# A change to a kernel

A Trainium2 kernel in raw Bass. Each change is traced through the code before it is run; then its result is given, and at the end why.

## The inputs

The reference program's inputs, by name, type and shape:

~~~text
x: float32 [1024, 512]
src: int32 [16384]
dst: int32 [16384]
edge_weight: float32 [16384]
L0_gnn_W: float32 [512, 512]
L0_gnn_bias: float32 [512]
L0_ffn_Wg: float32 [64, 512]
L0_ffn_bg: float32 [64]
L0_ffn_gamma: float32 [64, 512]
L0_ffn_beta: float32 [64, 512]
L0_ffn_W1: float32 [64, 512, 256]
L0_ffn_b1: float32 [64, 256]
L0_ffn_W3: float32 [64, 512, 256]
L0_ffn_b3: float32 [64, 256]
L0_ffn_W2: float32 [64, 256, 512]
L0_ffn_b2: float32 [64, 512]
L0_ffn_gs: float32 [512]
L0_ffn_bs: float32 [512]
L0_ffn_Ws1: float32 [512, 32]
L0_ffn_bs1: float32 [32]
L0_ffn_Ws3: float32 [512, 32]
L0_ffn_bs3: float32 [32]
L0_ffn_Ws2: float32 [32, 512]
L0_ffn_bs2: float32 [512]
~~~

## The kernel

This version passes the check below. Parts that the changes do not touch are left out, as marked.

~~~python
import numpy as np
import concourse.bass as bass
from concourse import mybir
from contextlib import ExitStack
N, D = 1024, 512
EDGES = 16384
EXPERTS, HID, HS = 64, 256, 32
EPS = 1e-5
P = 128
NB = N // P
DC = D // P
HC = HID // P
TILES = EDGES // P
WIN = 16
QUAD = 4
CAP = 80
ROUNDS = -(-N // CAP)
LIST = ROUNDS * CAP
# ... lines 19 to 24 stand in the diff
    f32, i32, u32 = mybir.dt.float32, mybir.dt.int32, mybir.dt.uint32
    ALU = mybir.AluOpType
    ACT = mybir.ActivationFunctionType
    AX = mybir.AxisListType.X
    ds = bass.ds
    ctx = ExitStack()
    with ctx:
        def sb(name, shape, dt=f32):
            return ctx.enter_context(nc.sbuf_tensor(name, shape, dt))
        def sem(name):
            return ctx.enter_context(nc.semaphore(name))
        nx_rows = nc.dram_tensor("nx_rows", (N, D), f32).ap()
        slots = nc.dram_tensor("slots", (EXPERTS * LIST, REC), f32).ap()
        y_rows = nc.dram_tensor("y_rows", (2 * N, D), f32).ap()
        w13 = sb("w13", [P, RING, 2, DC, HID])
        w2 = sb("w2", [P, RING, HC, D])
        X = sb("X", [P, NB, D])
        A = sb("A", [P, (N + WIN) * 8])
        HW = sb("HW", [P, NB, D])
        GW = sb("GW", [P, DC, D])
        osl = sb("osl", [P, 2, 8, P])
        M = sb("M", [P, 2, QUAD, P])
        xh = sb("xh", [P, 2, D])
        xhT = sb("xhT", [P, 2, DC, P])
        AT = sb("AT", [P, 2, NB, P])
        eT = sb("eT", [P, 3, P])
        wrow = sb("wrow", [1, 2 * P])
        wbase = wrow[:, P:2 * P].bitcast(i32)
        rounds_sb = sb("rounds_sb", [1, 2], i32)
        ident = sb("ident", [P, P])
        ones = sb("ones", [P, P])
        iota = sb("iota", [P, P])
        tokcol = sb("tokcol", [P, 1])
        eps_c = sb("eps_c", [P, 1])
        mhalf = sb("mhalf", [P, 1])
        stats = sb("stats", [P, 6 * NB])
# ... lines 61 to 65 left out
        R = sb("R", [P, DC, P])
        bc = sb("bc", [P, P])
        rowWg = sb("rowWg", [P, EXPERTS])
        gs4 = sb("gs4", [P, 2, DC])
        small = sb("small", [P, 256])
        raw_wg, raw_g, raw_b = AT[0:64, 0, 0:4, :], AT[0:64, 0, 4:8, :], AT[0:64, 1, 0:4, :]
        raw_b13 = AT[0:64, 1, 4:8, :]
        edge_src, edge_dst = xhT[:, 0, 0, :].bitcast(i32), xhT[:, 0, 1, :].bitcast(i32)
        edge_w = xhT[:, 0, 2, :]
        d8 = xhT[:, 0, 3, :].bitcast(i32)
        shi = xhT[:, 1, 0, :].bitcast(i32)
# ... lines 77 to 84 stand in the diff
        route_buf = osl[:, :, :, :].rearrange("p a b c -> p (a b c)")
        xt = route_buf[:, 0:512]
        nx = [route_buf[:, 512:1024], xh[:, 0, :]]
        tmp = route_buf[:, 1024:1536]
        nxT = [xhT[:, i, :, :] for i in range(2)]
# ... lines 90 to 116 stand in the diff
        mv2 = small[:, 16:32].rearrange("p (s a) -> p s a", a=2)
        ve1, r1, nm1 = small[:, 32:40], small[:, 40:48], small[:, 48:56]
        ve2, r2, nm2, s2 = small[:, 56:64], small[:, 64:72], small[:, 72:80], small[:, 80:88]
# ... lines 120 to 137 stand in the diff
        x_in = [sem(f"x_in{i}") for i in range(4)]
        late_in = sem("late_in")
        consts = sem("consts")
        sentinel_out = sem("sentinel_out")
        dve_chain = sem("dve_chain")
# ... lines 143 to 146 left out
        edges_ready = sem("edges_ready")
# ... lines 148 to 150 left out
        wsb_ready = sem("wsb_ready")
        sums_done = sem("sums_done")
        stats_ready = sem("stats_ready")
        std_ready = sem("std_ready")
        xh_ready = sem("xh_ready")
        xhT_ps = sem("xhT_ps")
# ... lines 157 to 163 stand in the diff
        a_chain = sem("a_chain")
        win_chain = sem("win_chain")
# ... lines 166 to 176 left out
        stack_ready, rank_ps, stackT_ready, rank_read = (sem(s) for s in (
            "stack_ready", "rank_ps", "stackT_ready", "rank_read"))
        z_ps, z_added = sem("z_ps"), sem("z_added")
        rec_ready = sem("rec_ready")
        rec_out = [sem(f"rec_out{i}") for i in range(2)]
        count_ready, count_ps = sem("count_ready"), sem("count_ps")
        tokens_ready = sem("tokens_ready")
        xg_clear = sem("xg_clear")
        w_in = [sem(f"w_in{i}") for i in range(RING)]
# ... lines 186 to 195 stand in the diff
        held = sem("held")
        def hold(engine):
            engine.sem_inc(held, 1)
# ... lines 199 to 202 left out
        @block.sync
        def _(sp):
# ... lines 205 to 214 stand in the diff
            sp.dma_start(raw_b13[:, 0:2, :], b1.rearrange(v3, c=HC)).then_inc(raw_in, 16)
            sp.dma_start(raw_b13[:, 2:4, :], b3.rearrange(v3, c=HC)).then_inc(raw_in, 16)
            sp.dma_start(gs4[:, 0, :], gs.rearrange("(p c) -> p c", c=DC)).then_inc(small_in, 16)
            sp.dma_start(gs4[:, 1, :], bs.rearrange("(p c) -> p c", c=DC)).then_inc(small_in, 16)
            sp.dma_start(bc[:, 0:64], bg.partition_broadcast(P)).then_inc(small_in, 16)
            sp.dma_start(bc[:, 64:96], bs1.partition_broadcast(P)).then_inc(small_in, 16)
# ... lines 221 to 226 stand in the diff
                sp.dma_start(w13[:, u, 0, :, :].rearrange("p c h -> p (c h)"), W1v[e]).then_inc(w_in[u], 16)
                sp.dma_start(w13[:, u, 1, :, :].rearrange("p c h -> p (c h)"), W3v[e]).then_inc(w_in[u], 16)
# ... lines 229 to 244 left out
            with sp.Fori(0, R2) as r:
# ... lines 246 to 253 left out
                with sp.If(r + 1 < R2):
                    for u in range(RING):
# ... lines 256 to 264 stand in the diff
            for s in range(NB):
                sp.wait_ge(fin_ready, s + 1)
                sp.dma_start(out[s * P:(s + 1) * P, :], X[:, s, :]).then_inc(out_done, 16)
            sp.wait_ge(out_done, 16 * NB)
        @block.gpsimd
        def _(pool):
# ... lines 271 to 273 left out
            g.affine_select(out=ident[:, :], in_=ones[:, :], pattern=[[-1, P]], compare_op=ALU.is_equal,
                            fill=0.0, base=0, channel_multiplier=1).then_inc(consts, 1)
            g.iota(iota[:, :], pattern=[[1, P]], base=0, channel_multiplier=0,
                   allow_small_or_imprecise_dtypes=True).then_inc(consts, 1)
            g.iota(tokcol[:, :], pattern=[[1, 1]], base=0, channel_multiplier=1,
# ... lines 279 to 299 stand in the diff
                ins.then_inc(pool_chain, 1)
                pool.wait_ge(pool_chain, pool_n[0])
            def scatter_records(s):
                pool.wait_ge(rec_ready, s + 1)
# ... lines 304 to 311 stand in the diff
            for s in range(NB + 2):
# ... lines 313 to 321 left out
                if s < NB:
                    pool.wait_ge(mv2_ready, s + 1)
                    link(g.tensor_scalar(ve2[:, c], mv2[:, s, 1:2], EPS, None, ALU.add))
                    link(g.tensor_tensor(r2[:, c], ve2[:, c], mhalf[:, :], ALU.pow))
                    link(g.tensor_tensor(s2[:, c], ve2[:, c], r2[:, c], ALU.mult))
# ... lines 327 to 335 stand in the diff
            R2 = pool.value_load(rounds_sb[0:1, 1:2], min_val=1, max_val=ROUNDS)
            def gather(col, b):
                g.indirect_dma_start(xg[b], None, nx_rows, bass.IndirectOffsetOnAxis(ap=idx_g[:, col:col + 1], axis=0),
                                     bounds_check=N - 1, oob_is_err=False).then_inc(xg_in[b], 16)
# ... lines 340 to 374 stand in the diff
                group(0, True, False)
# ... lines 376 to 383 stand in the diff
            a.memzero(A[:, :]).then_inc(a_chain, 1)
            act.wait_ge(raw_transposed, 1)
            a.copy(R[:, :, 0:64], bank[2][:, 0:256].rearrange("p (c e) -> p c e", c=DC)).then_inc(raw_evac, 1)
            a.copy(gT[:, :, :].rearrange("p c e -> p (c e)"), bank[2][:, 256:512]).then_inc(raw_evac, 1)
            act.wait_ge(raw_transposed, 2)
            a.copy(bT[:, :, :].rearrange("p c e -> p (c e)"), bank[3][:, 0:256]).then_inc(raw_evac, 1)
# ... lines 390 to 402 stand in the diff
            at_half(0)
# ... lines 404 to 427 left out
            with act.Fori(0, R2) as r:
                def group(g, first):
                    base = r * EXPERTS + g * RING
                    def silu(u):
                        act.wait_ge(h_ps, base + u + 1)
                        for m in range(HC):
                            ins = a.activation(sl[u % 2][:, m, :], bank[2 + u % 2][:, m * CAP:(m + 1) * CAP], ACT.Silu,
                                               bias=b13T[:, 0, m, ds(g * RING + u, 1)])
# ... lines 436 to 444 stand in the diff
                        if u:
# ... lines 446 to 452 left out
        def _(dve):
            v = nc.vector
            chain = [0]
            def link(ins):
# ... lines 457 to 473 stand in the diff
            link(v.tensor_copy(eT[:, :, :].rearrange("p a t -> p (a t)"), bank[0][:, 0:3 * P]))
            link(v.tensor_copy(wrow[:, :], bank[1][0:1, 0:2 * P]))
            link(v.tensor_reduce(rounds_sb[0:1, 0:1], wrow[:, P:2 * P], AX, ALU.max))
            v.tensor_copy(wbase, wrow[:, 0:P]).then_inc(edges_ready, 1)
# ... lines 478 to 500 stand in the diff
            R1 = dve.value_load(rounds_sb[0:1, 0:1], min_val=1, max_val=N // WIN)
            def sum_pair(r, j, with_x):
                if with_x:
                    for u in range(2):
                        b = j * 2 + u
                        v.tensor_scalar(xh[:, u, :], X[:, ds(b, 1), :].rearrange("p a n -> p (a n)"),
                                        mv[:, ds(b, 1), 0], rstd[:, ds(b, 1)],
# ... lines 508 to 531 stand in the diff
            with dve.If(more > 1):
                with dve.Fori(1, R1) as r:
                    w = dve.snap(r * 3)
                    v.tensor_scalar(eT[:, 0, :], eT[:, 0, :], float(P), None, ALU.subtract).then_inc(win_chain, 1)
                    v.tensor_scalar(wrow[:, 0:P], wrow[:, 0:P], float(P), None, ALU.add).then_inc(win_chain, 1)
                    dve.wait_ge(win_chain, w - 1)
                    v.tensor_scalar(wbase, wrow[:, 0:P], float(8 * N), None, ALU.min).then_inc(win_chain, 1)
                    dve.wait_ge(win_chain, w)
                    hold(dve)
                    with dve.Fori(0, NB // 2) as j:
# ... lines 542 to 550 stand in the diff
            def relu_add(s):
# ... lines 552 to 555 left out
                v.scalar_tensor_tensor(X[:, s, :], tmp, 0.0, X[:, s, :], ALU.max, ALU.add).then_inc(x1_ready, 1)
                dve.wait_ge(x1_ready, s + 1)
                link(v.bn_stats(st6, X[:, s, :]))
# ... lines 559 to 612 stand in the diff
                    relu_add(s)
                if 2 <= s < NB + 2:
                    rank(s - 2)
                    if s == NB + 1:
# ... lines 617 to 621 left out
                        v.tensor_copy(rounds_sb[0:1, 1:2], nround).then_inc(tokens_ready, 1)
                if s < NB:
                    dve.wait_ge(xt_ready, s + 1)
                    link(v.bn_stats(st6, xt))
                    v.bn_aggr(mv2[:, s, :], st6).then_inc(mv2_ready, 1)
            dve.wait_ge(tokens_ready, 1)
            R2 = dve.value_load(rounds_sb[0:1, 1:2], min_val=1, max_val=ROUNDS)
            with dve.Fori(0, R2) as r:
                dve.wait_ge(list_ps, r + 1)
                v.tensor_copy(TOK, bank[6][0:CAP, 0:64])
                v.tensor_copy(DROW, bank[6][0:CAP, 64:128])
                v.tensor_copy(CW, bank[6][0:CAP, 128:192]).then_inc(list_ready, 1)
                def rows(gi, u, count):
                    dve.wait_ge(xe_ps, count)
                    b = u % 2
                    for c in range(DC):
                        e = gi * RING + u
                        ins = v.tensor_scalar(xe[b][:, c, :], bank[b][:, c * CAP:(c + 1) * CAP], gT[:, c, ds(e, 1)],
                                              bT[:, c, ds(e, 1)], ALU.mult, ALU.add)
                    ins.then_inc(xe_ready, 1)
                rows(0, 0, r * EXPERTS + 1)
                def group(gi, last):
                    base = r * EXPERTS + gi * RING
                    for u in range(RING):
# ... lines 646 to 648 left out
                        for m in range(HC):
                            ins = v.scalar_tensor_tensor(hT[u % 2][:, m, :], bank[4 + u % 2][:, m * CAP:(m + 1) * CAP],
                                                         b13T[:, 1, m, ds(gi * RING + u, 1)], sl[u % 2][:, m, :],
                                                         ALU.add, ALU.mult)
                        ins.then_inc(hT_ready, 1)
# ... lines 654 to 661 stand in the diff
                v.tensor_tensor(X[:, s, :], X[:, s, :], yfin[:, s, 1, :], ALU.add).then_inc(fin_ready, 1)
        @block.tensor
        def _(pe):
# ... lines 665 to 682 left out
                ins = t.transpose(bank[3][:, 256 + 64 * c:320 + 64 * c], raw_b13[:, c, :], id64)
# ... lines 684 to 689 stand in the diff
                ins = t.matmul(bank[1][:, 320:384], ones[:, :], Wsb[:, c, :], start=(c == 0), stop=(c == DC - 1))
            ins.then_inc(sums_done, 1)
            pe.wait_ge(edges_ready, 1)
            R1 = pe.value_load(rounds_sb[0:1, 0:1], min_val=1, max_val=N // WIN)
            pe.wait_ge(gw_in, 16)
            def pair(r, j, with_x):
                half = pe.snap((r * (NB // 2) + j) * 4)
                quad = pe.snap(half * 2)
                for u in range(2):
                    if with_x:
                        pe.wait_ge(xh_ready, j * 2 + u + 1)
                        for c in range(DC):
                            ins = t.transpose(bank[4 + u][:, c * P:(c + 1) * P], xh[:, u, c:c + DC * (P - 1) + 1:DC], ident[:, :])
                        ins.then_inc(xhT_ps, 1)
# ... lines 704 to 709 stand in the diff
                                           M[:, q % 2, k, :], start=True, stop=True)
                        ins.then_inc(quad_done[q % 2], 1)
                    if with_x:
                        pe.wait_ge(xhT_ready, j * 2 + u + 1)
                        for c in range(DC):
                            ins = t.matmul(bank[6 + u][:, :], xhT[:, u, c, :], GW[:, c, :], start=(c == 0), stop=(c == DC - 1))
                        ins.then_inc(hw_ps, 1)
# ... lines 717 to 787 left out
            with pe.Fori(0, R2) as r:
                pe.wait_ge(list_in, (r + 1) * 16)
                hold(pe)
                for a in range(3):
# ... lines 792 to 805 stand in the diff
                        pe.wait_ge(xe_ready, base + u + 1)
# ... lines 807 to 812 left out
                    def down(u):
                        pe.wait_ge(hT_ready, base + u + 1)
                        for m in range(HC):
                            ins = t.matmul(bank[6 + u % 2][0:CAP, :], hT[u % 2][:, m, :], w2[:, u, m, :],
                                           start=(m == 0), stop=(m == HC - 1))
# ... lines 818 to 824 stand in the diff
                    down(RING - 1)
# ... lines 826 to 847 left out
~~~

## The check

Each version is built for the chip and then run in the instruction-level simulator with its race detector on. The run must end, and the outputs must be finite and agree with the reference within bounds. A version can fail by a data race, a semaphore race, a deadlock, NaN or inf, wrong values, a read of memory that it has not written, or a refusal by the build. The simulator fills memory that was never written with NaN and refuses most reads of bytes that still belong to an earlier tile.

## Change 1, to the kernel above

~~~diff
--- before.py
+++ after.py
@@ -19,6 +19,8 @@
 REC = 4
 RING = 8
 GROUPS = EXPERTS // RING
+XG, AHEAD = 8, 6
+YS = 4
 NOWHERE = 60000.0
 def moe_gnn(nc, x, src, dst, ew, W, bias, Wg, bg, gamma, beta, W1, b1, W3, b3, W2, b2,
             gs, bs, Ws1, bs1, Ws3, bs3, Ws2, bs2, out):
@@ -77,8 +79,8 @@
         slo = xhT[:, 1, 1, :].bitcast(i32)
         key = xhT[:, 1, 2, :]
         slof = xhT[:, 1, 3, :]
-        Ws = xh[:, 0, 0:4 * 64].rearrange("p (c n) -> p c n", c=DC)
-        Wsb = xh[:, 0, 4 * 64:8 * 64].rearrange("p (c n) -> p c n", c=DC)
+        Ws = HW[:, NB - 1, 0:4 * 64].rearrange("p (c n) -> p c n", c=DC)
+        Wsb = HW[:, NB - 1, 4 * 64:8 * 64].rearrange("p (c n) -> p c n", c=DC)
         sentinel = HW[:, 0:5, :].rearrange("p b d -> p (b d)")[:, 0:EXPERTS * LIST * REC // P]
         biasB = M[:, 0, :, :].rearrange("p a b -> p (a b)")
         stackB = M[0:97, 1, :, :].rearrange("p a b -> p (a b)")
@@ -90,27 +92,35 @@
         vr = route_buf[:, 1536:1664]
         er = route_buf[:, 1664:1760]
         sg = route_buf[:, 1760:1856]
-        oh = [[GW[:, 0, 128 * i + 64 * k:128 * i + 64 * k + 64] for k in range(2)] for i in range(2)]
+        oh = [GW[:, 0, 128 * i:128 * i + 128].rearrange("p (k e) -> p k e", k=2) for i in range(2)]
         Mk = [GW[:, 1, 64 * i:64 * i + 64] for i in range(2)]
         C = GW[:, 1, 128:192]
         tb = GW[:, 1, 192:256]
         junk = GW[:, 1, 256:320]
         hsig = GW[:, 1, 320:352]
+        slot = GW[:, 1, 352:352 + 2 * NB].bitcast(i32).rearrange("p (s k) -> p s k", k=2)
+        weighted = GW[:, 1, 384:448]
         stack = [GW[:, 2, 128 * i:128 * i + 97] for i in range(2)]
         before = GW[:, 0, 256:384]
         stackT = [GW[0:97, 3, 128 * i:128 * i + 128] for i in range(2)]
         late = A[:, :]
-        xg = [late[0:CAP, 512 * i:512 * i + 512] for i in range(2)]
-        xe = [late[:, 1024 + 320 * i:1344 + 320 * i].rearrange("p (c t) -> p c t", c=DC) for i in range(2)]
-        sl = [late[:, 1664 + 160 * i:1824 + 160 * i].rearrange("p (m t) -> p m t", m=HC) for i in range(2)]
-        hT = [late[:, 1984 + 160 * i:2144 + 160 * i].rearrange("p (m t) -> p m t", m=HC) for i in range(2)]
-        ysb = [late[0:CAP, 2304 + 512 * i:2816 + 512 * i] for i in range(2)]
-        L = late[0:EXPERTS, 3328:3328 + CAP * REC]
-        TOK = late[0:CAP, 3648:3648 + 64].bitcast(i32)
-        DROW = late[0:CAP, 3712:3712 + 64].bitcast(i32)
-        CW = late[0:CAP, 3776:3776 + 64]
-        idx_g = late[0:CAP, 3840:3840 + 10].bitcast(i32)
-        idx_s = late[0:CAP, 3856:3856 + 8].bitcast(i32)
+        xg = [late[0:CAP, 512 * i:512 * i + 512] for i in range(XG)]
+        o = 512 * XG
+        ysb = [late[0:CAP, o + 512 * i:o + 512 * i + 512] for i in range(YS)]
+        o += 512 * YS
+        xe = [late[:, o + 320 * i:o + 320 * i + 320].rearrange("p (c t) -> p c t", c=DC) for i in range(2)]
+        o += 640
+        sl = [late[:, o + 160 * i:o + 160 * i + 160].rearrange("p (m t) -> p m t", m=HC) for i in range(2)]
+        o += 320
+        hT = [late[:, o + 160 * i:o + 160 * i + 160].rearrange("p (m t) -> p m t", m=HC) for i in range(2)]
+        o += 320
+        L = late[0:EXPERTS, o:o + CAP * REC]
+        o += CAP * REC
+        TOK = late[0:CAP, o:o + 64].bitcast(i32)
+        DROW = late[0:CAP, o + 64:o + 128].bitcast(i32)
+        CW = late[0:CAP, o + 128:o + 192]
+        idx_g = late[0:CAP, o + 192:o + 192 + RING + AHEAD].bitcast(i32)
+        idx_s = late[0:CAP, o + 208:o + 208 + RING].bitcast(i32)
         yfin = w13[:, 0:4, :, :, :].rearrange("p r a c h -> p (r a c h)").rearrange(
             "p (s k d) -> p s k d", s=NB, k=2)
         mv1 = small[:, 0:16].rearrange("p (s a) -> p s a", a=2)
@@ -120,18 +130,16 @@
         m8, i8 = small[:, 88:96], small[:, 96:104].bitcast(u32)
         idf = [small[:, 104 + 2 * i:106 + 2 * i] for i in range(2)]
         ssum, rsum = small[:, 108:109], small[:, 109:110]
-        cw = [small[:, 110 + 2 * i:112 + 2 * i] for i in range(2)]
         pos = small[:, 114:116]
-        slot = [small[:, 116 + 2 * i:118 + 2 * i].bitcast(i32) for i in range(2)]
-        rec = [small[:, 120 + 8 * i:128 + 8 * i].rearrange("p (k a) -> p k a", k=2) for i in range(2)]
+        key8, w8 = small[:, 120:128], small[:, 128:136]
+        rec = small[:, 192:192 + NB * 2 * REC].rearrange("p (s k a) -> p s k a", k=2, a=REC)
         mn, mx, nwin = small[:, 136:137], small[:, 137:138], small[:, 138:139]
         spanf, spani = small[:, 139:140], small[:, 140:141].bitcast(i32)
         st6 = small[:, 142:148]
         caps = small[0:1, 150:150 + ROUNDS]
         over = small[0:1, 170:170 + ROUNDS]
         most, nround = small[0:1, 185:186], small[0:1, 186:187]
-        stdv = small[:, 192:200]
-        lo8 = [small[:, 200 + 8 * i:208 + 8 * i] for i in range(2)]
+        stdv = ve2
         bank = [ctx.enter_context(nc.psum_tensor(f"bank{i}", [P, 512], f32)) for i in range(8)]
         edges_in, gw_in, raw_in, small_in, ws_in = (sem(s) for s in (
             "edges_in", "gw_in", "raw_in", "small_in", "ws_in"))
@@ -157,7 +165,7 @@
         xhT_ready = sem("xhT_ready")
         hw_ps = sem("hw_ps")
         hw_ready = sem("hw_ready")
-        lo_copied = sem("lo_copied")
+        key_copied, osl_chain, m_pool = sem("key_copied"), sem("osl_chain"), sem("m_pool")
         osl_ready = sem("osl_ready")
         m_ready = sem("m_ready")
         quad_done = [sem("first_quad_done"), sem("second_quad_done")]
@@ -186,10 +194,10 @@
         list_in, list_ps, list_ready = sem("list_in"), sem("list_ps"), sem("list_ready")
         list_tok = sem("list_tok")
         idx_copied = sem("idx_copied")
-        xg_in = [sem(f"xg_in{i}") for i in range(2)]
+        xg_in = [sem(f"xg_in{i}") for i in range(XG)]
         xe_ps, xe_ready, h_ps, sl_ready, hT_ready, y_ps, y_ready = (sem(s) for s in (
             "xe_ps", "xe_ready", "h_ps", "sl_ready", "hT_ready", "y_ps", "y_ready"))
-        y_out = [sem(f"y_out{i}") for i in range(2)]
+        y_out = [sem(f"y_out{i}") for i in range(YS)]
         fin_in = [sem(f"fin_in{i}") for i in range(NB)]
         fin_ready = sem("fin_ready")
         out_done = sem("out_done")
@@ -205,10 +213,6 @@
             edge_view = [a.rearrange("(t p) -> t p", p=P) for a in (dst, src, ew)]
             for to, a in zip((edge_dst, edge_src, edge_w), edge_view):
                 sp.dma_start(to, a).then_inc(edges_in, 16)
-            xv = x.rearrange("(b p) d -> p b d", p=P)
-            for i in range(4):
-                sp.dma_start(X[:, 2 * i:2 * i + 2, :], xv[:, 2 * i:2 * i + 2, :]).then_inc(x_in[i], 16)
-            sp.dma_start(GW[:, :, :], W.rearrange("(p c) n -> p c n", c=DC)).then_inc(gw_in, 16)
             v3 = "e (c d) -> e c d"
             for to, a in ((raw_wg, Wg), (raw_g, gamma), (raw_b, beta)):
                 sp.dma_start(to, a.rearrange(v3, c=4)).then_inc(raw_in, 16)
@@ -221,6 +225,10 @@
             sp.dma_start(bc[:, 96:128], bs3.partition_broadcast(P)).then_inc(small_in, 16)
             sp.dma_start(Ws[:, :, 0:32], Ws1.rearrange("(p c) n -> p c n", c=DC)).then_inc(ws_in, 16)
             sp.dma_start(Ws[:, :, 32:64], Ws3.rearrange("(p c) n -> p c n", c=DC)).then_inc(ws_in, 16)
+            xv = x.rearrange("(b p) d -> p b d", p=P)
+            for i in range(4):
+                sp.dma_start(X[:, 2 * i:2 * i + 2, :], xv[:, 2 * i:2 * i + 2, :]).then_inc(x_in[i], 16)
+            sp.dma_start(GW[:, :, :], W.rearrange("(p c) n -> p c n", c=DC)).then_inc(gw_in, 16)
             sp.wait_ge(consts, 6)
             sp.dma_start(slots.rearrange("(p n) r -> p (n r)", p=P), sentinel).then_inc(sentinel_out, 16)
             def load_expert(e, u):
@@ -256,9 +264,9 @@
                         used = sp.snap(r * EXPERTS + (EXPERTS - RING + u + 1))
                         sp.wait_ge(y_ps, used)
                         load_expert(u, u)
-            last = sp.snap(R2 * (16 * EXPERTS // 2))
+            last = sp.snap(R2 * (16 * EXPERTS // YS))
             yv = y_rows.rearrange("(k s p) d -> s p k d", k=2, p=P)
-            for i in range(2):
+            for i in range(YS):
                 sp.wait_ge(y_out[i], last)
             for s in range(NB):
                 sp.dma_start(yfin[:, s, :, :], yv[s]).then_inc(fin_in[s], 16)
@@ -279,21 +287,44 @@
                    allow_small_or_imprecise_dtypes=True).then_inc(consts, 1)
             g.memset(mhalf[:, :], -0.5).then_inc(consts, 1)
             g.memset(sentinel, NOWHERE).then_inc(consts, 1)
-            pool.wait_ge(consts, 6)
+            g.memset(rec, 0.0).then_inc(consts, 1)
+            pool.wait_ge(consts, 7)
+            g.iota(rec[:, :, :, 0], pattern=[[P, NB], [0, 2]], base=0, channel_multiplier=1,
+                   allow_small_or_imprecise_dtypes=True).then_inc(consts, 1)
+            g.iota(rec[:, :, :, 1], pattern=[[P, NB], [N, 2]], base=0, channel_multiplier=1,
+                   allow_small_or_imprecise_dtypes=True).then_inc(consts, 1)
+            pool.wait_ge(small_in, 80)
+            pool.wait_ge(ws_in, 32)
+            for c in range(DC):
+                g.tensor_scalar(R[:, c, 64:128], Ws[:, c, :], gs4[:, 0, c:c + 1], None, ALU.mult)
+                ins = g.tensor_scalar(Wsb[:, c, :], Ws[:, c, :], gs4[:, 1, c:c + 1], None, ALU.mult)
+            ins.then_inc(wsb_ready, 1)
             pool.wait_ge(edges_ready, 1)
             R1 = pool.value_load(rounds_sb[0:1, 0:1], min_val=1, max_val=N // WIN)
-            with pool.Fori(0, R1) as r:
-                with pool.Fori(0, NB // 2) as j:
-                    for h in range(4):
-                        at = (r * (NB // 2) + j) * 4 + h
-                        g.tensor_copy(lo8[h % 2], eT[:, 1, ds(j * 32 + 8 * h, 8)]).then_inc(lo_copied, 1)
-                        pool.wait_ge(lo_copied, at + 1)
+            def pair(r, j, first):
+                half = (r * (NB // 2) + j) * 4
+                for h in range(4):
+                    g.tensor_copy(key8, eT[:, 0, ds(j * 32 + 8 * h, 8)]).then_inc(key_copied, 1)
+                    g.tensor_copy(w8, eT[:, 2, ds(j * 32 + 8 * h, 8)]).then_inc(key_copied, 1)
+                    pool.wait_ge(key_copied, (half + (h + 1)) * 2)
+                    for q in (2 * h, 2 * h + 1):
+                        if not first or q >= 2:
+                            pool.wait_ge(quad_done[q % 2], half + q // 2)
                         hold(pool)
-                        for k in range(8):
-                            ins = g.tensor_scalar(osl[:, h % 2, k, :], iota[:, :], lo8[h % 2][:, k:k + 1], None, ALU.is_equal)
-                        ins.then_inc(osl_ready, 1)
-                        pool.wait_ge(a_chain, at * 8 + 1)
-                        hold(pool)
+                        for k in range(QUAD - 1):
+                            t = (q % 2) * QUAD + k
+                            ins = g.tensor_scalar(M[:, q % 2, k, :], iota[:, :], key8[:, t:t + 1], w8[:, t:t + 1],
+                                                  ALU.is_equal, ALU.mult)
+                        ins.then_inc(m_pool, 1)
+            pair(0, 0, True)
+            with pool.Fori(1, NB // 2) as j:
+                pair(0, j, False)
+            with pool.If(R1 > 1):
+                with pool.Fori(1, R1) as r:
+                    pool.wait_ge(win_chain, r * 3)
+                    hold(pool)
+                    with pool.Fori(0, NB // 2) as j:
+                        pair(r, j, False)
             pool_n = [0]
             def link(ins):
                 pool_n[0] += 1
@@ -304,8 +335,8 @@
                 if s == 0:
                     pool.wait_ge(sentinel_out, 16)
                 for k in range(2):
-                    g.indirect_dma_start(slots, bass.IndirectOffsetOnAxis(ap=slot[s % 2][:, k:k + 1], axis=0),
-                                         rec[s % 2][:, k, :], None).then_inc(rec_out[s % 2], 16)
+                    g.indirect_dma_start(slots, bass.IndirectOffsetOnAxis(ap=slot[:, s, k:k + 1], axis=0),
+                                         rec[:, s, k, :], None).then_inc(rec_out[s % 2], 16)
             pool.wait_ge(edges_ready, 3)
             link(g.affine_select(out=before, in_=ones[:, :], pattern=[[1, P]], compare_op=ALU.is_gt,
                                  fill=0.0, base=0, channel_multiplier=-1))
@@ -327,9 +358,8 @@
                     link(g.tensor_tensor(nm2[:, c], mv2[:, s, 0:1], r2[:, c], ALU.mult))
                     g.tensor_scalar(nm2[:, c], nm2[:, c], -1.0, None, ALU.mult).then_inc(r2_ready, 1)
             pool.wait_ge(at_ps, 2 * NB)
-            g.memset(xg[0], 0.0).then_inc(xg_clear, 1)
-            g.memset(xg[1], 0.0).then_inc(xg_clear, 1)
-            pool.wait_ge(xg_clear, 2)
+            g.memset(late[0:CAP, 0:512 * XG], 0.0).then_inc(xg_clear, 1)
+            pool.wait_ge(xg_clear, 1)
             pool.wait_ge(nx_out[0], 16 * NB // 2)
             pool.wait_ge(nx_out[1], 16 * NB // 2)
             pool.wait_ge(tokens_ready, 1)
@@ -340,35 +370,36 @@
             def scatter(u, count):
                 pool.wait_ge(y_ready, count)
                 hold(pool)
-                g.indirect_dma_start(y_rows, bass.IndirectOffsetOnAxis(ap=idx_s[:, u:u + 1], axis=0), ysb[u % 2], None,
-                                     bounds_check=2 * N - 1, oob_is_err=False).then_inc(y_out[u % 2], 16)
+                g.indirect_dma_start(y_rows, bass.IndirectOffsetOnAxis(ap=idx_s[:, u:u + 1], axis=0), ysb[u % YS], None,
+                                     bounds_check=2 * N - 1, oob_is_err=False).then_inc(y_out[u % YS], 16)
             with pool.Fori(0, R2) as r:
                 pool.wait_ge(list_ready, r + 1)
                 hold(pool)
-                g.tensor_copy(idx_g[:, 0:2], TOK[:, 0:2]).then_inc(idx_copied, 1)
+                g.tensor_copy(idx_g[:, 0:AHEAD], TOK[:, 0:AHEAD]).then_inc(idx_copied, 1)
                 pool.wait_ge(idx_copied, r * (2 * GROUPS + 1) + 1)
                 hold(pool)
-                gather(0, 0)
-                gather(1, 1)
+                for u in range(AHEAD):
+                    gather(u, u)
                 def group(gi, first, last):
-                    n = RING if last else RING + 2
+                    n = RING if last else RING + AHEAD
                     base = r * EXPERTS + gi * RING
-                    pool.wait_ge(xg_in[0], (r * (EXPERTS // 2) + gi * (RING // 2) + 1) * 16)
-                    pool.wait_ge(xg_in[1], (r * (EXPERTS // 2) + gi * (RING // 2) + 1) * 16)
+                    for b in range(AHEAD):
+                        pool.wait_ge(xg_in[b], (r * GROUPS + gi + 1) * 16)
                     hold(pool)
                     g.tensor_copy(idx_g[:, 0:n], TOK[:, ds(gi * RING, n)]).then_inc(idx_copied, 1)
                     if not first:
-                        pool.wait_ge(y_out[0], (r * (EXPERTS // 2) + gi * (RING // 2)) * 16)
-                        pool.wait_ge(y_out[1], (r * (EXPERTS // 2) + gi * (RING // 2)) * 16)
+                        for b in range(YS):
+                            pool.wait_ge(y_out[b], (r * (EXPERTS // YS) + gi * (RING // YS)) * 16)
                         hold(pool)
                     g.tensor_copy(idx_s[:, :], DROW[:, ds(gi * RING, RING)]).then_inc(idx_copied, 1)
                     pool.wait_ge(idx_copied, r * (2 * GROUPS + 1) + gi * 2 + 3)
                     hold(pool)
                     for u in range(RING):
-                        if not (last and u >= RING - 2):
-                            pool.wait_ge(xe_ps, base + u + 1)
-                            hold(pool)
-                            gather(u + 2, u % 2)
+                        if not (last and u >= RING - AHEAD):
+                            if not first or u + AHEAD >= XG:
+                                pool.wait_ge(xe_ps, base + (u + AHEAD - XG + 1))
+                                hold(pool)
+                            gather(u + AHEAD, (u + AHEAD) % XG)
                         if u:
                             scatter(u - 1, base + u)
                     scatter(RING - 1, base + RING)
@@ -376,8 +407,8 @@
                 with pool.Fori(1, GROUPS - 1) as gi:
                     group(gi, False, False)
                 group(GROUPS - 1, False, True)
-                for i in range(2):
-                    pool.wait_ge(y_out[i], (r + 1) * (16 * EXPERTS // 2))
+                for b in range(YS):
+                    pool.wait_ge(y_out[b], (r + 1) * (16 * EXPERTS // YS))
         @block.scalar
         def _(act):
             a = nc.scalar
@@ -390,13 +421,44 @@
             a.copy(b13T[:, :, :, :].rearrange("p a m e -> p (a m e)"), bank[3][:, 256:512]).then_inc(raw_evac, 1)
             act.wait_ge(stats_ready, 1)
             a.activation(stdv, mv[:, :, 1], ACT.Sqrt, bias=eps_c[:, :]).then_inc(std_ready, 1)
+            act.wait_ge(edges_ready, 1)
+            R1 = act.value_load(rounds_sb[0:1, 0:1], min_val=1, max_val=N // WIN)
             act.wait_ge(sentinel_out, 16)
-            with act.Fori(0, NB // 2) as j:
-                for u in range(2):
-                    act.wait_ge(xhT_ps, j * 2 + u + 1)
-                    a.copy(xhT[:, u, :, :].rearrange("p c n -> p (c n)"), bank[4 + u][:, :]).then_inc(xhT_ready, 1)
-                    act.wait_ge(hw_ps, j * 2 + u + 1)
-                    a.copy(HW[:, ds(j * 2 + u, 1), :].rearrange("p a n -> p (a n)"), bank[6 + u][:, :]).then_inc(hw_ready, 1)
+            act.wait_ge(sums_done, 1)
+            def one_hots(half, j, h, first):
+                if not first or h >= 2:
+                    act.wait_ge(quad_done[1], half + (h - 1))
+                for k in range(8):
+                    ins = a.activation(osl[:, h % 2, k, :], iota[:, :], ACT.Abs, bias=eT[:, 1, ds(j * 32 + 8 * h + k, 1)])
+                ins.then_inc(osl_chain, 1)
+                act.wait_ge(osl_chain, half + (h + 1))
+                a.activation(osl[:, h % 2, :, :], osl[:, h % 2, :, :], ACT.Relu, scale=-1.0, bias=1.0).then_inc(osl_ready, 1)
+            def x_transposed(g, u):
+                act.wait_ge(xhT_ps, g + 1)
+                a.copy(xhT[:, u, :, :].rearrange("p c n -> p (c n)"), bank[4 + u][:, :]).then_inc(xhT_ready, 1)
+            def x_times_w(g, u):
+                act.wait_ge(hw_ps, g + 1)
+                a.copy(HW[:, ds(g, 1), :].rearrange("p a n -> p (a n)"), bank[6 + u][:, :]).then_inc(hw_ready, 1)
+            def pair(j, first):
+                half = j * 4
+                one_hots(half, j, 0, first)
+                if not first:
+                    x_times_w(j * 2 - 1, 1)
+                x_transposed(j * 2, 0)
+                one_hots(half, j, 1, first)
+                one_hots(half, j, 2, first)
+                x_times_w(j * 2, 0)
+                x_transposed(j * 2 + 1, 1)
+                one_hots(half, j, 3, first)
+            pair(0, True)
+            with act.Fori(1, NB // 2) as j:
+                pair(j, False)
+            x_times_w(NB - 1, 1)
+            with act.If(R1 > 1):
+                with act.Fori(1, R1) as r:
+                    with act.Fori(0, NB // 2) as j:
+                        for h in range(4):
+                            one_hots((r * (NB // 2) + j) * 4, j, h, False)
             def at_half(s):
                 act.wait_ge(at_ps, 2 * s + 1)
                 a.copy(AT[:, s % 2, 0:4, :].rearrange("p k n -> p (k n)"), bank[2 * (s % 2)][:, :]).then_inc(at_act, 1)
@@ -436,9 +498,9 @@
                         ins.then_inc(sl_ready, 1)
                     def result(u):
                         act.wait_ge(y_ps, base + u + 1)
-                        if not first or u >= 2:
-                            act.wait_ge(y_out[u % 2], (r * (EXPERTS // 2) + g * (RING // 2) + u // 2) * 16)
-                        a.activation(ysb[u % 2], bank[6 + u % 2][0:CAP, :], ACT.Copy,
+                        if not first or u >= YS:
+                            act.wait_ge(y_out[u % YS], (r * (EXPERTS // YS) + g * (RING // YS) + u // YS) * 16)
+                        a.activation(ysb[u % YS], bank[6 + u % 2][0:CAP, :], ACT.Copy,
                                      scale=CW[:, ds(g * RING + u, 1)]).then_inc(y_ready, 1)
                     for u in range(RING):
                         silu(u)
@@ -457,17 +519,28 @@
                 chain[0] += 1
                 ins.then_inc(dve_chain, 1)
                 dve.wait_ge(dve_chain, chain[0])
+            def mark(ins):
+                chain[0] += 1
+                ins.then_inc(dve_chain, 1)
+                return chain[0]
+            def need(*marks):
+                dve.wait_ge(dve_chain, max(marks))
             link(v.memset(eps_c[:, :], EPS))
             dve.wait_ge(edges_in, 48)
-            link(v.tensor_scalar(d8, edge_dst, 3, None, ALU.arith_shift_left))
-            link(v.tensor_scalar(shi, edge_src, 7, None, ALU.arith_shift_right))
-            link(v.tensor_scalar(slo, edge_src, P - 1, None, ALU.bitwise_and))
-            link(v.tensor_tensor(key, d8, shi, ALU.add))
-            link(v.tensor_copy(slof, slo))
-            link(v.tensor_reduce(mn, d8, AX, ALU.min))
-            link(v.tensor_reduce(mx, d8, AX, ALU.max))
-            link(v.tensor_scalar(key, key, mn, None, ALU.subtract))
-            link(v.tensor_tensor(spani, mx, mn, ALU.subtract))
+            c_d8 = mark(v.tensor_scalar(d8, edge_dst, 3, None, ALU.arith_shift_left))
+            c_hi = mark(v.tensor_scalar(shi, edge_src, 7, None, ALU.arith_shift_right))
+            c_lo = mark(v.tensor_scalar(slo, edge_src, P - 1, None, ALU.bitwise_and))
+            need(c_d8)
+            mark(v.tensor_reduce(mn, d8, AX, ALU.min))
+            c_mx = mark(v.tensor_reduce(mx, d8, AX, ALU.max))
+            need(c_hi)
+            c_key = mark(v.tensor_tensor(key, d8, shi, ALU.add))
+            need(c_lo, c_mx)
+            mark(v.tensor_scalar(slof, slo, -1.0, None, ALU.mult))
+            c_sp = mark(v.tensor_tensor(spani, mx, mn, ALU.subtract))
+            need(c_key)
+            mark(v.tensor_scalar(key, key, mn, None, ALU.subtract))
+            need(c_sp)
             link(v.tensor_scalar(spani, spani, 7, None, ALU.arith_shift_right))
             v.tensor_scalar(nwin, spani, 1.0, None, ALU.add).then_inc(edge_prepped, 1)
             dve.wait_ge(edges_transposed, 1)
@@ -478,23 +551,11 @@
             for b in range(NB):
                 if b % 2 == 0:
                     dve.wait_ge(x_in[b // 2], 16)
-                link(v.bn_stats(stats[:, 6 * b:6 * b + 6], X[:, b, :]))
+                c_st = mark(v.bn_stats(stats[:, 6 * b:6 * b + 6], X[:, b, :]))
+            need(c_st)
+            for b in range(NB):
                 ins = v.bn_aggr(mv[:, b, :], stats[:, 6 * b:6 * b + 6])
-                if b < NB - 1:
-                    link(ins)
-                else:
-                    ins.then_inc(stats_ready, 1)
-            dve.wait_ge(small_in, 80)
-            dve.wait_ge(ws_in, 32)
-            for c in range(DC):
-                link(v.tensor_scalar(R[:, c, 64:128], Ws[:, c, :], gs4[:, 0, c:c + 1], None, ALU.mult))
-                ins = v.tensor_scalar(Wsb[:, c, :], Ws[:, c, :], gs4[:, 1, c:c + 1], None, ALU.mult)
-                if c < DC - 1:
-                    link(ins)
-            ins.then_inc(wsb_ready, 1)
-            dve.wait_ge(sums_done, 1)
-            link(v.tensor_copy(rowWg[:, :], bank[1][:, 256:320]))
-            link(v.tensor_tensor(bc[:, 64:128], bc[:, 64:128], bank[1][:, 320:384], ALU.add))
+            ins.then_inc(stats_ready, 1)
             dve.wait_ge(std_ready, 1)
             link(v.reciprocal(rstd[:, :], stdv))
             dve.wait_ge(edges_ready, 1)
@@ -508,24 +569,25 @@
                                         ALU.subtract, ALU.mult).then_inc(xh_ready, 1)
                 done = dve.snap((r * (NB // 2) + j) * 4)
                 added = dve.snap(done * (2 * QUAD))
-                def sums(q):
-                    dve.wait_ge(quad_done[q % 2], done + (q // 2 + 1))
+                def bases(q):
                     _, at = nc.values_load_multi_w_load_instructions(
                         wbase[0:1, ds(j * 32 + QUAD * q, QUAD)], engines=[mybir.EngineType.DVE],
                         min_val=0, max_val=8 * N, skip_runtime_bounds_check_because="DVE bounded them by min and the keys are >= 0")
+                    return at
+                def sums(q, at):
+                    dve.wait_ge(quad_done[q % 2], done + (q // 2 + 1))
                     for k in range(QUAD):
                         to = A[:, ds(at[k], P)]
                         dve.wait_ge(a_chain, added + (QUAD * q + k + 1))
                         v.tensor_tensor(to, to, bank[2 + q % 2][:, k * P:(k + 1) * P], ALU.add).then_inc(a_chain, 1)
                 for q in range(8):
-                    for k in range(QUAD):
-                        t = j * 32 + QUAD * q + k
-                        ins = v.tensor_scalar(M[:, q % 2, k, :], iota[:, :], eT[:, 0, ds(t, 1)], eT[:, 2, ds(t, 1)],
-                                              ALU.is_equal, ALU.mult)
-                    ins.then_inc(m_ready, 1)
+                    t, k = j * 32 + (QUAD * q + QUAD - 1), QUAD - 1
+                    v.tensor_scalar(M[:, q % 2, k, :], iota[:, :], eT[:, 0, ds(t, 1)], eT[:, 2, ds(t, 1)],
+                                    ALU.is_equal, ALU.mult).then_inc(m_ready, 1)
                     if q:
-                        sums(q - 1)
-                sums(7)
+                        sums(q - 1, at)
+                    at = bases(q)
+                sums(7, at)
             with dve.Fori(0, NB // 2) as j:
                 sum_pair(0, j, True)
             more = dve.snap(R1)
@@ -542,9 +604,14 @@
                         sum_pair(r, j, False)
             dve.wait_ge(a_chain, R1 * TILES + 1)
             dve.wait_ge(hw_ps, NB)
+            dve.wait_ge(sums_done, 1)
+            link(v.tensor_copy(rowWg[:, :], bank[1][:, 256:320]))
+            link(v.tensor_tensor(bc[:, 64:128], bc[:, 64:128], bank[1][:, 320:384], ALU.add))
             v.memset(C, 0.0).then_inc(edges_ready, 1)
             dve.wait_ge(edges_ready, 2)
-            v.memset(junk, 0.0).then_inc(edges_ready, 1)
+            for i in range(2):
+                ins = v.memset(stack[i][:, 96:97], 1.0)
+            ins.then_inc(edges_ready, 1)
             def at_half(s):
                 dve.wait_ge(at_ps, 2 * s + 2)
                 v.tensor_copy(AT[:, s % 2, 4:8, :].rearrange("p k n -> p (k n)"), bank[2 * (s % 2) + 1][:, :]).then_inc(at_dve, 1)
@@ -559,54 +626,58 @@
                 v.bn_aggr(mv1[:, s, :], st6).then_inc(mv1_ready, 1)
             def route(t):
                 i = t % 2
+                cw = rec[:, t, :, 2]
                 dve.wait_ge(route_ps, t + 1)
-                link(v.scalar_tensor_tensor(tb, rowWg[:, :], mv2[:, t, 0:1], bc[:, 0:64], ALU.mult, ALU.add))
+                c_tb = mark(v.scalar_tensor_tensor(tb, rowWg[:, :], mv2[:, t, 0:1], bc[:, 0:64], ALU.mult, ALU.add))
+                mark(v.tensor_tensor(vr[:, 64:128], bank[7][:, 64:128], bc[:, 64:128], ALU.add))
+                need(c_tb)
                 link(v.scalar_tensor_tensor(vr[:, 0:64], bank[7][:, 0:64], s2[:, t:t + 1], tb, ALU.mult, ALU.add))
-                link(v.tensor_tensor(vr[:, 64:128], bank[7][:, 64:128], bc[:, 64:128], ALU.add))
                 v.tensor_scalar(er, vr[:, 0:96], -87.0, None, ALU.max).then_inc(vr_ready, 1)
+                if t >= 1:
+                    add_shared(t - 1)
                 dve.wait_ge(er_ready, t + 1)
                 link(v.tensor_scalar(er, er, 1.0, None, ALU.add))
                 link(v.reciprocal(sg, er))
-                link(v.max(m8, sg[:, 0:64]))
-                link(v.max_index(i8, m8, sg[:, 0:64]))
-                link(v.tensor_copy(idf[i], i8[:, 0:2]))
-                link(v.tensor_tensor(ssum, m8[:, 0:1], m8[:, 1:2], ALU.add))
-                link(v.reciprocal(rsum, ssum))
-                link(v.tensor_scalar(cw[i], m8[:, 0:2], rsum, None, ALU.mult))
-                for k in range(2):
-                    link(v.tensor_scalar(oh[i][k], iota[:, 0:64], idf[i][:, k:k + 1], None, ALU.is_equal))
-                link(v.tensor_scalar(tb, oh[i][0], cw[i][:, 0:1], None, ALU.mult))
-                link(v.scalar_tensor_tensor(stack[i][:, 0:64], oh[i][1], cw[i][:, 1:2], tb, ALU.mult, ALU.add))
-                link(v.tensor_tensor(Mk[i], oh[i][0], oh[i][1], ALU.add))
-                link(v.tensor_tensor(hsig, vr[:, 64:96], sg[:, 64:96], ALU.mult))
-                link(v.tensor_tensor(stack[i][:, 64:96], hsig, vr[:, 96:128], ALU.mult))
-                v.memset(stack[i][:, 96:97], 1.0).then_inc(stack_ready, 1)
+                c_m8 = mark(v.max(m8, sg[:, 0:64]))
+                c_hs = mark(v.tensor_tensor(hsig, vr[:, 64:96], sg[:, 64:96], ALU.mult))
+                need(c_m8)
+                c_i8 = mark(v.max_index(i8, m8, sg[:, 0:64]))
+                c_ss = mark(v.tensor_tensor(ssum, m8[:, 0:1], m8[:, 1:2], ALU.add))
+                need(c_hs, c_i8)
+                c_id = mark(v.tensor_copy(idf[i], i8[:, 0:2]))
+                mark(v.tensor_tensor(stack[i][:, 64:96], hsig, vr[:, 96:128], ALU.mult))
+                need(c_ss, c_id)
+                c_rs = mark(v.reciprocal(rsum, ssum))
+                c_oh = mark(v.tensor_tensor(oh[i], iota[:, 0:64].unsqueeze(1).broadcast_to([P, 2, 64]),
+                                            idf[i].unsqueeze(2).broadcast_to([P, 2, 64]), ALU.is_equal))
+                need(c_rs)
+                c_cw = mark(v.tensor_scalar(cw, m8[:, 0:2], rsum, None, ALU.mult))
+                need(c_oh)
+                mark(v.tensor_tensor(Mk[i], oh[i][:, 0, :], oh[i][:, 1, :], ALU.add))
+                need(c_cw)
+                link(v.tensor_scalar(weighted, oh[i][:, 0, :], rec[:, t, 0, 2:3], None, ALU.mult))
+                v.scalar_tensor_tensor(stack[i][:, 0:64], oh[i][:, 1, :], rec[:, t, 1, 2:3], weighted,
+                                       ALU.mult, ALU.add).then_inc(stack_ready, 1)
             def rank(t):
                 i = t % 2
                 dve.wait_ge(rank_ps, t + 1)
                 v.tensor_copy(stackT[i], bank[7][0:97, 0:P]).then_inc(stackT_ready, 1)
                 for k in range(2):
-                    link(v.tensor_tensor_reduce(out=junk, in0=oh[i][k], in1=bank[7][:, 128:192], scale=1.0, scalar=0.0,
-                                                op0=ALU.mult, op1=ALU.add, accum_out=pos[:, k:k + 1]))
-                if t >= 2:
-                    dve.wait_ge(rec_out[i], 32 * (t // 2))
-                link(v.scalar_tensor_tensor(slot[i], idf[i], float(LIST), pos, ALU.mult, ALU.add))
-                for k in range(2):
-                    link(v.tensor_scalar(rec[i][:, k, 0:1], tokcol[:, :], float(P * t), None, ALU.add))
-                    link(v.tensor_scalar(rec[i][:, k, 1:2], tokcol[:, :], float(P * t + N * k), None, ALU.add))
-                    link(v.tensor_copy(rec[i][:, k, 2:3], cw[i][:, k:k + 1]))
-                    link(v.memset(rec[i][:, k, 3:4], 0.0))
-                v.tensor_tensor(C, C, Mk[i], ALU.add).then_inc(rec_ready, 1)
-                dve.wait_ge(rec_ready, t + 1)
+                    c_pos = mark(v.tensor_tensor_reduce(out=junk if k else tb, in0=oh[i][:, k, :], in1=bank[7][:, 128:192],
+                                                        scale=1.0, scalar=0.0, op0=ALU.mult, op1=ALU.add,
+                                                        accum_out=pos[:, k:k + 1]))
+                mark(v.tensor_tensor(C, C, Mk[i], ALU.add))
+                need(c_pos)
+                v.scalar_tensor_tensor(slot[:, t, :], idf[i], float(LIST), pos, ALU.mult, ALU.add).then_inc(rec_ready, 1)
+            def add_shared(t):
+                dve.wait_ge(z_ps, t + 1)
+                v.tensor_tensor(X[:, t, :], X[:, t, :], bank[6][:, :], ALU.add).then_inc(z_added, 1)
             at_half(0)
             for s in range(NB + 3):
                 if s + 1 < NB:
                     if s >= 1:
                         dve.wait_ge(out_ps, s)
                     at_half(s + 1)
-                if s >= 3:
-                    dve.wait_ge(z_ps, s - 2)
-                    v.tensor_tensor(X[:, s - 3, :], X[:, s - 3, :], bank[6][:, :], ALU.add).then_inc(z_added, 1)
                 if 2 <= s < NB + 2:
                     route(s - 2)
                 if s < NB:
@@ -654,8 +725,8 @@
                 with dve.Fori(0, GROUPS - 1) as gi:
                     group(gi, False)
                 group(GROUPS - 1, True)
-                for i in range(2):
-                    dve.wait_ge(y_out[i], (r + 1) * (16 * EXPERTS // 2))
+                for i in range(YS):
+                    dve.wait_ge(y_out[i], (r + 1) * (16 * EXPERTS // YS))
             for s in range(NB):
                 dve.wait_ge(fin_in[s], 16)
                 link(v.tensor_tensor(X[:, s, :], X[:, s, :], yfin[:, s, 0, :], ALU.add))
@@ -684,6 +755,7 @@
             ins.then_inc(raw_transposed, 1)
             pe.wait_ge(raw_evac, 4)
             pe.wait_ge(wsb_ready, 1)
+            pe.wait_ge(edges_ready, 1)
             for c in range(DC):
                 t.matmul(bank[1][:, 256:320], ones[:, :], R[:, c, 0:64], start=(c == 0), stop=(c == DC - 1))
             for c in range(DC):
@@ -704,6 +776,7 @@
                     for q in range(4 * u, 4 * u + 4):
                         if q % 2 == 0:
                             pe.wait_ge(osl_ready, half + (q // 2 + 1))
+                        pe.wait_ge(m_pool, quad + (q + 1))
                         pe.wait_ge(m_ready, quad + (q + 1))
                         for k in range(QUAD):
                             ins = t.matmul(bank[2 + q % 2][:, k * P:(k + 1) * P], osl[:, (q // 2) % 2, (q % 2) * QUAD + k, :],
@@ -792,14 +865,14 @@
                     ins = t.transpose(bank[6][0:CAP, 64 * a:64 * a + 64], L[:, a:a + REC * (CAP - 1) + 1:REC], ident[0:64, 0:64])
                 ins.then_inc(list_ps, 1)
                 def rows(u, count):
-                    pe.wait_ge(xg_in[u % 2], count * 16)
+                    pe.wait_ge(xg_in[u % XG], count * 16)
                     for c in range(DC):
-                        ins = t.transpose(bank[u % 2][:, c * CAP:(c + 1) * CAP], xg[u % 2][:, c:c + DC * (P - 1) + 1:DC], ident[0:CAP, 0:CAP])
+                        ins = t.transpose(bank[u % 2][:, c * CAP:(c + 1) * CAP], xg[u % XG][:, c:c + DC * (P - 1) + 1:DC], ident[0:CAP, 0:CAP])
                     ins.then_inc(xe_ps, 1)
-                rows(0, r * (EXPERTS // 2) + 1)
+                rows(0, r * GROUPS + 1)
                 def group(gi, last):
                     base = r * EXPERTS + gi * RING
-                    pairs = r * (EXPERTS // 2) + gi * (RING // 2)
+                    turn = r * GROUPS + gi
                     uses = (r * GROUPS + gi + 1) * 48
                     def up(u):
                         pe.wait_ge(w_in[u], uses)
@@ -818,7 +891,7 @@
                         ins.then_inc(y_ps, 1)
                     for u in range(RING):
                         if not (last and u == RING - 1):
-                            rows(u + 1, pairs + ((u + 1) // 2 + 1))
+                            rows(u + 1, turn + ((u + 1) // XG + 1))
                         up(u)
                         if u:
                             down(u - 1)
~~~

### Trace

1. Hunks in order.
- Constants XG=8, AHEAD=6, YS=4.
- `Ws`/`Wsb` move from `xh` to `HW` block 7.
- `oh`, `slot`, `weighted` in GW; ring views in `late` re-laid; `rec` in small 192:256, `key8`/`w8` in 120:136, `stdv = ve2`.
- Semaphores `key_copied`, `osl_chain`, `m_pool` are new; `xg_in` has 8, `y_out` 4.
- SP: x and W loads come later; `last` uses YS.
- Pool: presets `rec`, makes R/Wsb, writes three of four M columns per quad, deeper gathers.
- Scalar: one-hots by Abs/Relu.
- Vector: looser chains, one M column per quad, late `rowWg`, new `route`/`rank`/`add_shared`; the `s >= 3` block goes.
- PE: waits `edges_ready`, `m_pool`; rings modulo XG.

2. Space in `late`. o = 4096, +2048 = 6144, +640 = 6784, +320 = 7104, +320 = 7424, L +320 = 7744. `idx_g` is 7936:7950, `idx_s` 7952:7960; A has (1024+16)*8 = 8320. It fits without overlap.

3. `Ws` in HW block 7. `sentinel` covers 64*1040*4/128 = 2080 columns, blocks 0 to 4. The scalar engine's copy into block 7 comes after `act.wait_ge(sums_done, 1)`, after PE's reads of `Wsb`. PE's sums write bank 1, which Vector reads for `wrow`; the added `pe.wait_ge(edges_ready, 1)` closes that.

4. `consts`. SP waits 6; the seventh increment is the `rec` memset, queued behind the sentinel memset on Pool. A Q7 core reaches an instruction only after its share of the one before, and completion needs all eight cores, so the sixth is complete first. Pool waits 7 before the iotas over `rec`.

5. M with two writers. Pool at q waits `quad_done[q % 2]` at half + q//2: j=0, q=2 wants 1 (q=0 done); j=1, q=0 wants 4; j=3, q=7 wants 15. Each is the previous user of that half of M. Vector writes column 3 at q after `sums(q-2)` has waited on the same quad. PE waits both `m_pool` and `m_ready` at quad+q+1. `key_copied` rises 2 per h and is awaited at (half+h+1)*2. In later windows Pool waits `win_chain` r*3, and Vector changes `eT[:, 0]` only after `sums(7)`, hence after Pool's copies. Ordered.

6. One-hots. `slof` = -slo, so Abs(iota - slo) then Relu(1 - that) gives exactly 1 or 0. The slot of h was last read by odd quad 2(h-2)+1, count half+h-1, which is what the wait says. Could the scalar engine and PE block each other? h=2 needs q1 done, which needs only h=0; `x_times_w(2j)` needs q3, so h=1, issued; `x_transposed(2j+1)` needs PE's u=1 transposes, before q4; h=3 needs q3; the next pair's h=0 needs q5. No cycle.

7. Late read of bank 1. `rowWg` is now copied after the last `a_chain` value, while PE will soon transpose A into banks 0 to 3. What PE waits on before that stands in the left-out lines, so this stays open and carries no verdict.

8. Route and rank. `c_tb`, `c_m8`, `c_i8`, `c_ss`, `c_id`, `c_oh`, `c_cw` each precede their readers with a `need` of an equal or larger mark. `slot` waits for `c_pos`. `rec_ready` follows the `cw` and `slot` writes. C is written after `rank_ps`, and the next `stack_ready` comes later in the queue. How the final count over C is signalled is left out.

9. `add_shared`, by count. Old loop: `for s in range(NB + 3)` with `if s >= 3`, so s = 3..10 adds blocks 0..7 and `z_added` ends at 8. New: `if t >= 1: add_shared(t - 1)` inside `route(t)`, called under `2 <= s < NB + 2`, so t = 0..7. First trip t=0 adds nothing; t=1 adds block 0; t=4 adds block 3; t=7 adds block 6. At s=10, `s + 1 < NB`, `2 <= s < NB + 2` and `s < NB` are all false. Is block 7 added elsewhere? The name `add_shared` exists only in the new text, and left-out lines are old text. Line offsets agree: 559 to 626 is +67, the hunk grows by 4, and 654 to 725 is +71, so nothing is inserted between. `add_shared(NB - 1)` is never issued; `z_added` ends at 7.

10. Consequence. At the least, X block 7 lacks its shared-expert term and the last 128 rows are wrong. Does the run get that far? PE writes `bank[6][0:CAP, ...]` with the list transposes. In the passing code Vector's read of bank 6 for block 7 is at s=10, after `tokens_ready` at s=9, and its only increment is `z_added` to 8. The next Vector increment printed after it is `list_ready`, which itself waits for `list_ps`. So the passing code can order that read before PE's overwrite of bank 6 only by a wait on `z_added` at 8, in PE or in an engine it depends on. The exact line is left out, but without it the passing version would have a bank 6 race. With 7 increments that wait never ends: PE does not reach `list_ps`, Vector stays at `dve.wait_ge(list_ps, r + 1)`, Pool at `list_ready`, and SP never gets its `y_out` counts.

11. Expert rings, briefly. Gather u+6 goes to slot (u+6)%8 and waits `xe_ps` base+u-1, the previous use of the slot: u=2 wants base+1, expert 0 of the group. `xg_in[b]` gains 16 per group. `y_out[u % 4]` counts gi*2 + u//4. These agree.

12. Weighing. The missing eighth `add_shared` is certain on every schedule. It should be met first as a stall on `z_added` before the list transposes, ahead of any comparison of outputs. Wrong values in block 7 are the fallback if no such wait exists; the bank 1 read of step 7 is only possible. The forecast is a deadlock.

Verdict before the run: it deadlocks (chance of passing: 3 in 100).

### Result

The version failed with a data race.

~~~text
RaceCondition: Single-core race (core 0)
WRITE(small) without proper synchronization with prior op READ(small) which is Pool instruction #25, but this WRITE is only synchronized with Pool instructions through #24.
Prior Instruction I-376 :  PL TensorScalarPtr out=[dt.float32@M_set:[[1024, 128], [1, 128]]] in=[dt.float32@iota_set:[[128, 128], [1, 128]], dt.float32@small_set+120:[[256, 128], [1, 1]], dt.float32@small_set+128:[[256, 128], [1, 1]]] op0=AluOpType.is_equal reverse0=False op1=AluOpType.mult reverse1=False apply_transpose=False is_tensor_scalar_addr=False is_scalar_tensor_tensor=False is_tensor_tensor_scan=False negate_second_output=False 
Current Instruction I-383 :  PL TensorCopy out=[dt.float32@small_set+120:[[256, 128], [1, 8]]] in=[dt.float32@eT_set+8:[[384, 128], [1, 8]]]  update:S[key_copied]++1
~~~

## Trying a fix

Pool instruction #25, the READ, is the M product of h=0, q=0, k=0: `small_set+120` and `+128` are `key8` and `w8`. The WRITE, from `eT_set+8`, is the `key8` copy of h=1, which knows Pool only through #24, the h=0 `w8` copy awaited on `key_copied`. The change replaced the alternating `lo8` by one buffer; no wait covers the products before the next copies. Each h ends its reads with two `m_pool` increments, so a repair can await (half + h) * 2 before both copies. A second buffer would need 16 more columns of the crowded `small`. This wait serves window and pair boundaries too. The slip of step 9 is separate but certain: `add_shared(NB - 1)` is missing, so it is issued after the loop.

~~~diff
--- before.py
+++ after.py
@@ -305,4 +305,7 @@
                 half = (r * (NB // 2) + j) * 4
                 for h in range(4):
+                    if not first or h:
+                        pool.wait_ge(m_pool, (half + h) * 2)
+                        hold(pool)
                     g.tensor_copy(key8, eT[:, 0, ds(j * 32 + 8 * h, 8)]).then_inc(key_copied, 1)
                     g.tensor_copy(w8, eT[:, 2, ds(j * 32 + 8 * h, 8)]).then_inc(key_copied, 1)
@@ -696,4 +699,5 @@
                     link(v.bn_stats(st6, xt))
                     v.bn_aggr(mv2[:, s, :], st6).then_inc(mv2_ready, 1)
+            add_shared(NB - 1)
             dve.wait_ge(tokens_ready, 1)
             R2 = dve.value_load(rounds_sb[0:1, 1:2], min_val=1, max_val=ROUNDS)
~~~

At h the earlier halves have issued exactly (half + h) * 2 increments of `m_pool`, all from products already queued on Pool, so the wait ends and covers every read of `key8` and `w8`. The eighth add stands where the old s=10 add stood in Vector order and brings `z_added` to 8. No buffer grows. The open risk is step 7: the late read of bank 1 may race PE's transposes, depending on left-out waits. A pass is more likely than not. Chance of passing: 72 in 100.

The patched version passed the check.

The run confirms that the two edits together suffice for the check; the patched version was not run on a chip. The `m_pool` wait gives the single buffers the order that the checker demands. It gives up starting the next `key8` copies while the last products of the previous half are unfinished. Neither edit ran alone, so what the missing `add_shared(NB - 1)` would have done is not shown. The risk named for bank 1 raised nothing. One sentence of the try is too wide: at the start of a later window the wait on `win_chain` already covered the earlier products, and it was within a window that no wait covered the products of the half just before.

## Why change 1 failed

The rule comes from the message: the checker wants proper synchronization for a write after a read on Pool too. Before the change, `lo8[h % 2]` alternated two buffers, and `pool.wait_ge(a_chain, at * 8 + 1)` stood between two uses of one buffer.

On a chip, by the Trainium skill's GPSIMD page, a core starts the next instruction after finishing its share of the last. Both operands start at partition 0, so the same core reads and rewrites each partition: only the checker objects.

The trace in hindsight. Step 5 went wrong. It quoted "`key_copied` rises 2 per h and is awaited at (half+h+1)*2" and closed with "Ordered". That wait orders copy before read; the reverse, the last read of `key8` before the next copy into it, was never asked. Writing out h=0 and then h=1 with `first` true shows six reads and a copy with no wait between. The old code showed the need: the sums behind its `a_chain` wait needed PE's matmuls, which had waited for `osl_ready`, so the earlier reads of `lo8` were complete.

Step 12 therefore ranked a later fault first, and its forecast that the run would first meet a deadlock was wrong. Step 9's finding stands in the code: before the patch, block 7 is never added. The patched version supplies `add_shared(NB - 1)` and passes. Whether the omission deadlocks, as step 10 argues, or gives wrong values was not run.

To carry over. When a Pool loop copies operands into a scratch buffer that it uses again, look for a wait, direct or through other engines, or an explicit drain, that orders the last Pool read of the old contents before the next copy into that buffer, beside the wait or drain between copy and read; this checker demands both orders even on one engine.
